# A change to a kernel

A Trainium2 kernel in raw Bass. Each change is traced through the code before it is run; then its result is given, and at the end why.

## The inputs

From the reference program:

~~~python
kernel_name = 'mk_lm_tower_d1_tok_ids256_r4_71a524'
~~~

The reference program's inputs, by name, type and shape:

~~~text
x: int32 [32, 512]
mask_BS_i0_1: int32 [32, 512]
itok_BS_0_299: int32 [32, 512]
L0_tok_skill_w: float32 [21]
L0_tok_skill_b: float32 [21]
L0_tok_att_w: float32 [21]
L0_tok_att_b: float32 [21]
L0_tok_mast_w: float32 [22]
L0_tok_mast_b: float32 [22]
L0_tok_proj_w: float32 [64, 64]
L0_tok_proj_b: float32 [64]
L0_attn_E: float32 [64, 256]
L0_attn_Dx: float32 [256, 64]
L0_attn_Dy: float32 [256, 64]
L0_ffn_gamma: float32 [64]
L0_ffn_beta: float32 [64]
L0_ffn_Wr: float32 [64, 8]
L0_ffn_br: float32 [8]
L0_ffn_W1: float32 [8, 64, 128]
L0_ffn_b1: float32 [8, 128]
L0_ffn_W2: float32 [8, 128, 64]
L0_ffn_b2: float32 [8, 64]
~~~

## The kernel

This version passes the check below. Parts that the changes do not touch are left out, as marked.

~~~python
from contextlib import ExitStack
import numpy as np
import concourse.bass as bass
from concourse import mybir
F32 = mybir.dt.float32
F16 = mybir.dt.float16
BF16 = mybir.dt.bfloat16
I32 = mybir.dt.int32
U32 = mybir.dt.uint32
ALU = mybir.AluOpType
ACT = mybir.ActivationFunctionType
AX_X = mybir.AxisListType.X
P = 128
B, S = 32, 512
C = S // P
J = B * C
D = 64
NS = 256
NK = NS // P
E = 8
HID = 128
NP = E // 2
# ... lines 23 to 25 left out
PIECES = 3
KF = NF * PIECES * PIECES
DECAY = 0.97
EPS = 1e-5
L1_EPS = 1e-12
RSQRT_SEED = float(0x5F3759DF)
OFF = [0, 512, 896, 1152]
WIDE = [S - P * sc for sc in range(C)]
CAUSAL = OFF[-1] + WIDE[-1]
GROUP = 8
NG = J // GROUP
# ... lines 37 to 40 left out
    def __init__(self, eng, sem, base=0):
        self.eng, self.sem, self.base, self.n = eng, sem, base, 0
# ... lines 43 to 45 left out
    def last(self):
        self.eng.wait_ge(self.sem, self.base + self.n)
def wait(eng, sem, value):
    if not isinstance(value, int) or value > 0:
        eng.wait_ge(sem, value)
def program(nc, x, r, skill_w, skill_b, att_w, att_b, mast_w, mast_b, proj_w, proj_b, Ea, Dx, Dy, gamma, beta,
            Wr, br, W1, b1, W2, b2, ident, masks, decays, out):
    with ExitStack() as ctx:
        def sb(name, shape, dt=F32):
            return ctx.enter_context(nc.sbuf_tensor(name, shape, dt))
        def sem(name):
            return ctx.enter_context(nc.semaphore(name))
        def scratch(name, shape, dt):
# ... lines 59 to 65 stand in the diff
        xi, ri = sb("xi", [J, P], I32), sb("ri", [J, P], I32)
        xf, rf = sb("xf", [J, P]), sb("rf", [J, P])
        ident_f, mask_sb = sb("ident_f", [P, P]), sb("mask_sb", [P, 2 * P])
        causal_f = mask_sb[:, P:2 * P]
        ident_h, ident_b = sb("ident_h", [P, P], F16), sb("ident_b", [P, P], BF16)
        upto_b = sb("upto_b", [P, P], BF16)
        dec = sb("dec", [P, 2 * C + E])
        fold_f = sb("fold_f", [P, D])
        skill_T, right_T = sb("skill_T", [P, J]), sb("right_T", [P, J])
        skill_row = sb("skill_row", [J, P], BF16)
        right_parts = sb("right_parts", [P, J, 4], BF16)
# ... lines 77 to 79 left out
        table = sb("table", [NF, D + NS])
        table_c, table_cT = sb("table_c", [NF, D]), sb("table_cT", [D, NF])
        table_m = sb("table_m", [NF, 1])
        table_p = sb("table_p", [NF, PIECES, D + NS], BF16)
# ... lines 84 to 90 stand in the diff
        bet_wide = sb("bet_wide", [D, P])
        w1_sb, w1g = sb("w1_sb", [D, E, HID]), sb("w1g", [D, E, HID])
        w1T = sb("w1T", [HID, E, D])
        w1_scale, w1_inv = sb("w1_scale", [HID, E]), sb("w1_inv", [HID, E])
        w1_p = sb("w1_p", [HID, 2, E, 2, D], F16)
        w1k = sb("w1k", [P, 2, E, HID], F16)
        b1_sb, b1T = sb("b1_sb", [E, HID]), sb("b1T", [HID, E])
        w2_sb = sb("w2_sb", [HID, E, D])
        b2_sb, b2_pair = sb("b2_sb", [NP, P]), sb("b2_pair", [P, NP])
        wr_sb, wr_g, wr_r = sb("wr_sb", [P, E]), sb("wr_g", [P, E]), sb("wr_r", [P, E])
        wr_p = sb("wr_p", [P, PIECES, E], BF16)
        br_sb = sb("br_sb", [P, E])
        attempts = sb("attempts", [P, J])
        valid, feat_t = sb("valid", [P, J]), sb("feat_t", [P, J])
        feat = sb("feat", [P, NF, J])
        feat_r = sb("feat_r", [P, NF, J])
        stat_h0 = sb("stat_h0", [P, J, 6])
        mean_h0, var_h0 = sb("mean_h0", [P, J]), sb("var_h0", [P, J])
# ... lines 109 to 115 stand in the diff
        feat_k = sb("feat_k", [P, J * P], BF16)
        same = sb("same", [P, 2, C * (S + P)], BF16)
        def over(array, at, *shape):
# ... lines 119 to 126 stand in the diff
        factor = over(same_flat, 0, 2, S)
        xs = over(parts_flat, 2 * S, NK, S)
        pm = over(parts_flat, 9 * S, CAUSAL)
        ub, ub_t = over(same_flat, 2 * S, C, D), over(same_flat, 2 * S + C * D, C, D)
        aT, a_sq, ones_d = sb("aT", [P, 2 * P]), sb("a_sq", [P, 2 * P]), sb("ones_d", [P, 2, 2])
        ys = over(parts_flat, 4 * S, NK, S)
# ... lines 133 to 139 left out
        x_p, xT = sb("x_p", [P, C, 2 * D], F16), [sb("xT_even", [P, S], F16), sb("xT_odd", [P, S], F16)]
# ... lines 141 to 144 left out
        wb = [over(skill_rows[:], E * S, NP, S), over(parts_flat, 12 * S, NP, S)]
        hid = over(skill_rows[:], 0, E, S)
        tm = over(skill_rows[:], (E + NP) * S, NP, S)
        half, acc = over(parts_flat, 6 * S, 2, S), over(parts_flat, 8 * S, S)
        o_sb = sb("o_sb", [P, C, D])
# ... lines 150 to 158 stand in the diff
        ids_ready, gammas_in, wide_beta = sem("ids_ready"), sem("gammas_in"), sem("wide_beta")
        pe_tok_T, pe_wT, pe_bias = sem("pe_tok_T"), sem("pe_wT"), sem("pe_bias")
        projT_in, pe_tab, tab_c_in, pe_tabT, tabT_in, pe_g, table_ready = (
# ... lines 162 to 175 stand in the diff
        pe_xT, pe_lg, pe_hid, pe_zz, pe_wT2, pe_fold = (
            sem("pe_xT"), sem("pe_lg"), sem("pe_hid"), sem("pe_zz"), sem("pe_wT2"), sem("pe_fold"))
        ac_off, ac_aT, ac_sq, ac_xh, ac_xT = sem("ac_off"), sem("ac_aT"), sem("ac_sq"), sem("ac_xh"), sem("ac_xT")
        ac_gelu, ac_tanh, ac_wT = sem("ac_gelu"), sem("ac_tanh"), sem("ac_wT")
# ... lines 180 to 199 left out
        def wide(ap, n):
            return ap.unsqueeze(2).to_broadcast([ap.shape[0], ap.shape[1], n])
# ... lines 202 to 208 left out
        def _(sp):
            sp.dma_start(xi[:], x.rearrange("b (c p) -> (b c) p", p=P)).then_inc(ld_x, 16)
            sp.dma_start(ri[:], r.rearrange("b (c p) -> (b c) p", p=P)).then_inc(ld_x, 16)
            sp.dma_start(ident_f[:], ident).then_inc(ld_c, 16)
            sp.dma_start(mask_sb[:], masks).then_inc(ld_c, 16)
            sp.dma_start(dec[:], decays).then_inc(ld_c, 16)
            sp.dma_start(proj_sb[:], proj_w).then_inc(ld_w, 16)
            sp.dma_start(projb[:], proj_b.unsqueeze(0)).then_inc(ld_w, 16)
            sp.wait_ge(zeroed, 1)
            sp.dma_start(s4[0:D3, 0:1], skill_w.unsqueeze(1)).then_inc(ld_w, 16)
            sp.dma_start(s4[D3:2 * D3, 1:2], att_w.unsqueeze(1)).then_inc(ld_w, 16)
            sp.dma_start(s4[2 * D3:D, 2:3], mast_w.unsqueeze(1)).then_inc(ld_w, 16)
            sp.dma_start(s4[0:D3, 3:4], skill_b.unsqueeze(1)).then_inc(ld_w, 16)
            sp.dma_start(s4[D3:2 * D3, 3:4], att_b.unsqueeze(1)).then_inc(ld_w, 16)
            sp.dma_start(s4[2 * D3:D, 3:4], mast_b.unsqueeze(1)).then_inc(ld_w, 16)
            sp.dma_start(dx_sb[:], Dx.rearrange("(k p) d -> p k d", p=P)).then_inc(ld_w, 16)
            sp.wait_ge(rows_ready, 1)
            sp.dma_start(skill_row_d, skill_row[:]).then_inc(st_rows, 16)
            sp.wait_ge(st_rows, 16)
            rows = skill_row_d.rearrange("j p -> (j p)").unsqueeze(0)
            n = J * P // 4
            for q in range(4):
                sp.dma_start(skill_rows[:, q * n:(q + 1) * n],
                             rows[:, q * n:(q + 1) * n].to_broadcast([P, n])).then_inc(ld_rows[q], 16)
            sp.wait_ge(table_ready, 1)
            sp.dma_start(table_d, table_p[:]).then_inc(st_table, 16)
            sp.wait_ge(st_table, 16)
            sp.wait_ge(table_zeroed, 1)
            for g in range(PIECES):
# ... lines 238 to 251 stand in the diff
                wait(sp, dv_x, 2 * b)
                row = factor_d[bass.ds(b, 1)].rearrange("o two t -> o (two t)")
                sp.dma_start(factor.rearrange("p two t -> p (two t)"), row.to_broadcast([P, 2 * S]))\
                  .then_inc(ld_factor, 16)
            def store(b):
                sp.wait_ge(dv_out, b + 1)
                sp.dma_start(out[bass.ds(b, 1)].rearrange("o (c p) d -> p (o c) d", p=P), o_sb[:]).then_inc(st_out, 16)
            def spread(b, side):
# ... lines 260 to 262 left out
                for n in range(2):
                    rows = w_d[side:side + 1].rearrange("o (q two) t -> o two q t", two=2)[:, n]
                    sp.dma_start(wb[side][n * D:(n + 1) * D], rows.to_broadcast([D, NP, S])).then_inc(ld_wb, 16)
            def turn(i, att, rt, done, ahead, side):
                if ahead:
                    load_factor(i + 1)
                if rt:
# ... lines 270 to 276 stand in the diff
            turn(3, True, True, False, True, 1)
            with sp.Fori(0, B // 2 - 3) as two:
                turn(2 * two + 4, True, True, True, True, 0)
                turn(2 * two + 5, True, True, True, True, 1)
# ... lines 281 to 286 left out
            sp.wait_ge(st_out, 16 * B)
        @block.gpsimd
        def _(pool):
            pool.memset(s4[:], 0.0).then_inc(zeroed, 1)
            pool.dma_start(gam2[0:D, :], gamma.unsqueeze(1)).then_inc(ld_w3, 16)
            pool.dma_start(gam2[D:P, :], gamma.unsqueeze(1)).then_inc(ld_w3, 16)
            pool.dma_start(bet[:], beta.unsqueeze(1)).then_inc(ld_w3, 16)
            pool.dma_start(wr_sb[0:D, :], Wr).then_inc(ld_w3, 16)
            pool.dma_start(wr_sb[D:P, :], Wr).then_inc(ld_w3, 16)
            pool.dma_start(br_sb[:], br.unsqueeze(0).to_broadcast([P, E])).then_inc(ld_w3, 16)
# ... lines 297 to 302 stand in the diff
                    pool.wait_ge(h0_in, NG)
                wait(pool, po_ub, b)
                pool.tensor_tensor(ub_t[:], h_of(b), wide(mean_h0[:, bass.ds(b * C, C)], D), ALU.subtract)\
                    .then_inc(po_in, 1)
            def weighted_input(b):
                wait(pool, pe_a, b)
                pool.wait_ge(po_in, b + 1)
                pool.tensor_tensor(ub[:], ub_t[:], wide(u_scale[:, bass.ds(b * C, C)], D), ALU.mult).then_inc(po_ub, 1)
            def z_scale(b):
                pool.wait_ge(dv_var_z, b + 1)
                pool.tensor_tensor(t_z[:, 3, :], t_z[:, 2, :], power[:], ALU.pow).then_inc(po_z_scale, 1)
            def centred(b):
                pool.wait_ge(dv_h, b + 1)
                wait(pool, po_xc, b)
                pool.tensor_tensor(h_scale[:], t_h[:, 2, :], power[:], ALU.pow).then_inc(po_h_scale, 1)
                pool.tensor_tensor(xc_t[:], h_of(b), wide(h_mean[:], D), ALU.subtract).then_inc(po_xt, 1)
# ... lines 319 to 321 left out
                pool.tensor_tensor(xc[:], xc_t[:], wide(h_scale[:], D), ALU.mult).then_inc(po_xc, 1)
            def centred_low(b):
                pool.wait_ge(ac_xh, b + 1)
                pool.tensor_tensor(x_p[:, :, D:2 * D], xc[:], x_p[:, :, 0:D], ALU.subtract).then_inc(po_xl, 1)
            def add_pairs(b, n):
                pool.wait_ge(dv_tm, NP * b + 2 * n + 2)
                wait(pool, po_acc, b)
                pool.tensor_tensor(half[:, n, :], tm[:, 2 * n, :], tm[:, 2 * n + 1, :], ALU.add).then_inc(po_half, 1)
            def add_halves(b):
                pool.wait_ge(po_half, 2 * b + 2)
                wait(pool, pe_fold, b)
                pool.tensor_tensor(acc[:], half[:, 0, :], half[:, 1, :], ALU.add).then_inc(po_acc, 1)
            def turn(i, att, res, rt, mlp, done, ahead, side):
# ... lines 335 to 343 left out
                    centred_input(i + 1)
                if res:
                    centred_low(i - 1)
                if ahead:
# ... lines 348 to 353 stand in the diff
            turn(1, True, True, False, False, False, True, 1)
            turn(2, True, True, True, False, False, True, 0)
            turn(3, True, True, True, True, False, True, 1)
            with pool.Fori(0, B // 2 - 3) as two:
                turn(2 * two + 4, True, True, True, True, True, True, 0)
                turn(2 * two + 5, True, True, True, True, True, True, 1)
# ... lines 360 to 364 left out
            add_pairs(B - 1, 1)
            add_halves(B - 1)
        @block.scalar
# ... lines 368 to 374 stand in the diff
            act.wait_ge(ld_c, 48)
            act.activation(tanh_g[:], dec[:, 0:C], ACT.Gelu)
            zeros = feat_parts[:].rearrange("p j n -> p (j n)").bitcast(F32).rearrange("p (a b) -> p a b", b=P)
            act.activation(zeros, ident_f[:].unsqueeze(1).to_broadcast([P, J // 2, P]), ACT.Copy, scale=0.0)\
               .then_inc(parts_zeroed, 1)
            def group(g, side):
                act.wait_ge(pe_h0, g + 1)
                act.activation(h_all[:, bass.ds(g * GROUP * D, GROUP * D)], h0_bank[side][:, :], ACT.Copy)\
                   .then_inc(h0_in, 1)
                for n in range(GROUP // 2 - 1):
                    act.wait_ge(pe_g2, (GROUP // 2) * g + n + 1)
                    for k in range(2):
                        pre = bank[2 + n][:, k * NS:(k + 1) * NS]
                        act.activation(pre, pre, ACT.Relu,
                                       accum_out=upd_sum[:, bass.ds(g * GROUP + 2 * n + k, 1)]).then_inc(sum_a, 1)
# ... lines 390 to 395 stand in the diff
                act.activation(pm[:, OFF[sc] + P:OFF[sc] + WIDE[sc]], n_bank[sc % 2][:, P:WIDE[sc]], ACT.Copy)\
                   .then_inc(ac_off, 1)
            def attn_T(b):
                act.wait_ge(pe_a, b + 1)
                wait(act, pe_y, NK * b)
                act.activation(aT[:], az[:, 0:2 * P], ACT.Copy).then_inc(ac_aT, 1)
# ... lines 402 to 404 left out
            def centred_high(b):
                act.wait_ge(po_xc, b + 1)
                wait(act, pe_xT, b)
                act.activation(x_p[:, :, 0:D], xc[:], ACT.Copy).then_inc(ac_xh, 1)
            def centred_T(b, side):
                act.wait_ge(pe_xT, b + 1)
                wait(act, pe_hid, E * (b - 1))
                act.activation(xT[side][:], ly_x, ACT.Copy).then_inc(ac_xT, 1)
            def gelu(b, e):
                if isinstance(b, int) and b + e == 0:
                    act.wait_ge(weights_in, 1)
                act.wait_ge(pe_hid, E * b + e + 1)
                wait(act, pe_zz, NP * (b - 1) + e // 2 + 1)
                act.activation(hid[:, e, :], h_bank[e % 2][:, :], ACT.Gelu, bias=b1T[:, e:e + 1],
                               scale=w1_scale[:, e:e + 1]).then_inc(ac_gelu, 1)
# ... lines 420 to 422 left out
            def weights_T(b):
                act.wait_ge(pe_wT2, b + 1)
                wait(act, st_w, 16 * b)
                wait(act, dv_tm, NP * (b - 1))
                act.activation(wT[:], ly_w[0:C * E, :], ACT.Copy).then_inc(ac_wT, 1)
            def z_copy(b):
                act.wait_ge(pe_z, b + 1)
                wait(act, dv_h, b)
                act.activation(zv_sb[:], az_zv, ACT.Copy).then_inc(ac_z, 1)
# ... lines 432 to 479 left out
        def _(dve):
            s = Steps(dve, dve_set)
            def op(instruction):
                s.done(instruction)
                s.last()
            def rsqrt(y, v, t, chain):
                chain.done(dve.tensor_scalar(y.bitcast(I32), v.bitcast(I32), -0.5, RSQRT_SEED, ALU.mult, ALU.add))
                for _ in range(3):
                    chain.last()
                    chain.done(dve.tensor_tensor(t, y, y, ALU.mult))
                    chain.last()
                    chain.done(dve.scalar_tensor_tensor(t, t, -0.5, v, ALU.mult, ALU.mult))
                    chain.last()
                    chain.done(dve.scalar_tensor_tensor(y, t, 1.5, y, ALU.add, ALU.mult))
# ... lines 494 to 510 left out
            dve.tensor_copy(ident_h[:], ident_f[:]).then_inc(ids_ready, 1)
            dve.tensor_copy(ident_b[:], ident_f[:]).then_inc(ids_ready, 1)
# ... lines 513 to 525 left out
            dve.tensor_tensor(right_parts[:, :, 3], feat_t[:], right_parts[:, :, 2], ALU.subtract).then_inc(tok_in, 1)
# ... lines 527 to 533 left out
            dve.tensor_scalar(table_c[:], table[:, 0:D], table_m[:, 0:1], None, ALU.subtract).then_inc(tab_c_in, 1)
# ... lines 535 to 543 left out
            def equal(b, side):
# ... lines 545 to 551 left out
                dve.tensor_tensor(own, own, upto_b[:].unsqueeze(1).to_broadcast([P, C, P]), ALU.mult)\
                   .then_inc(same_in, 1)
# ... lines 554 to 586 left out
            dve.nop().then_inc(feats_in, 1)
# ... lines 588 to 591 left out
            def group(g, side):
# ... lines 593 to 596 left out
                dve.wait_ge(pe_g2, (GROUP // 2) * (g + 1))
                for k in range(2):
                    at = g * GROUP + GROUP - 2 + k
                    pre = bank[5][:, k * NS:(k + 1) * NS]
                    dve.tensor_scalar(pre, pre, 0.0, None, ALU.max, ALU.add,
                                      accum_out=upd_sum[:, bass.ds(at, 1)]).then_inc(sum_v, 1)
                dve.wait_ge(h0_bn, GROUP * (g + 1))
                dve.tensor_copy(stat_h0[:, bass.ds(g * GROUP, GROUP), :], stat_g[:, side]).then_inc(h0_stats, 1)
# ... lines 605 to 609 left out
            with dve.Fori(1, NG // 2 - 1) as pair:
# ... lines 611 to 614 left out
            features(NG - 1, 1)
            group(NG - 2, 0)
            group(NG - 1, 1)
            dve.wait_ge(h0_stats, NG)
            dve.wait_ge(sum_v, 2 * NG)
            dve.wait_ge(sum_a, (GROUP - 2) * NG)
            mean(stat_h0, mean_h0[:], feat_t[:], s)
# ... lines 622 to 692 stand in the diff
                    dve.wait_ge(pe_pre, NK * b + k + 1)
                    dve.scalar_tensor_tensor(relu_b[:, k, :], n_bank[k][:, :], 0.0, factor[:, 1, :], ALU.max, ALU.mult)\
                       .then_inc(dv_relu, 1)
                for k in range(NK):
                    dve.wait_ge(dv_relu, NK * b + k + 1)
                    dve.tensor_tensor_scan(xs[:, k, :], factor[:, 0, :], relu_b[:, k, :], 0.0, ALU.mult, ALU.add)\
# ... lines 699 to 704 left out
            def finish(b):
                dve.wait_ge(pe_fold, b + 1)
                wait(dve, st_out, 16 * b)
                dve.tensor_tensor(o_sb[:], ly_y.rearrange("p (c d) -> p c d", c=C), h_of(b), ALU.add)\
# ... lines 709 to 712 left out
            def gate(b, half):
                dve.wait_ge(pe_y, 2 * b + half + 1)
# ... lines 715 to 732 left out
            def z_var(b, s):
                s.last()
                dve.scalar_tensor_tensor(t_z[:, 2, :], t_z[:, 1, :], EPS, t_z[:, 0, :], ALU.mult, ALU.add).then_inc(dv_var_z, 1)
# ... lines 736 to 740 left out
            def h_stats(b, s):
                s.last()
                dve.nop().then_inc(dv_passed, 1)
# ... lines 744 to 767 left out
            def largest(b, s):
                s.last()
                dve.nop().then_inc(dv_passed, 1)
                for c in range(C):
                    s.done(dve.max(top[:, c, :], lg[:, c, :]))
            def which(b, s):
                s.last()
                dve.tensor_tensor(gap[:], top[:, :, 0], top[:, :, 1], ALU.subtract).then_inc(dv_gap, 1)
# ... lines 776 to 791 left out
            def merge(b, s):
# ... lines 793 to 796 left out
                dve.tensor_tensor(w_flat[:, 0:C * E].rearrange("p (e c) -> p c e", c=C), pick[:, 0], pick[:, 1],
                                  ALU.add).then_inc(dv_w, 1)
            def weigh(b, q, side):
                dve.wait_ge(pe_zz, NP * b + q + 1)
# ... lines 801 to 805 left out
            def turn(i, att, res, rt, mlp, done, ahead, side):
# ... lines 807 to 826 left out
                if att:
                    diagonal(i, 2)
                if res:
# ... lines 830 to 835 stand in the diff
                    h_var(r, n)
                if rt:
                    which(t, m)
# ... lines 839 to 851 left out
                    scan(i + 1)
                if mlp:
                    weigh(k, 2, 1 - side)
# ... lines 855 to 870 stand in the diff
            turn(3, True, True, True, True, False, True, 1)
            with dve.Fori(0, B // 2 - 3) as two:
                turn(2 * two + 4, True, True, True, True, True, True, 0)
                turn(2 * two + 5, True, True, True, True, True, True, 1)
# ... lines 875 to 881 left out
        def _(pe):
            pe.wait_ge(ld_c, 48)
            pe.wait_ge(ints_f, 2)
            pe.transpose(bank[1][:, 0:P], xf[:], ident_f[:])
            pe.transpose(bank[1][:, P:2 * P], rf[:], ident_f[:]).then_inc(pe_tok_T, 1)
# ... lines 887 to 896 left out
            pe.transpose(bank[3][0:D, D:D + NF], table_c[:], ident_f[0:NF, 0:NF]).then_inc(pe_tabT, 1)
            pe.wait_ge(tabT_in, 1)
            pe.matmul(bank[3][0:NF, P:P + NS], table_cT[:], dxT[:], start=True, stop=True).then_inc(pe_g, 1)
            def count(b, side):
                pe.wait_ge(same_in, b + 1)
# ... lines 902 to 919 left out
            def group(g, side):
                pe.wait_ge(featT_in, g + 1)
                wait(pe, h0_bn, GROUP * (g - 1))
# ... lines 923 to 926 left out
                for n in range(GROUP // 2):
                    if n < GROUP // 2 - 1:
                        wait(pe, sum_a, (GROUP - 2) * g + (2 * n + 2 - (GROUP - 2)) if not isinstance(g, int) or g
                             else 0)
                    else:
                        wait(pe, sum_v, 2 * g)
                    for k in range(2):
                        last = pe.matmul(bank[2 + n][:, k * NS:(k + 1) * NS],
                                         feat_k[:, bass.ds((g * GROUP + 2 * n + k) * P, P)],
                                         table_k[:, D:D + NS], start=True, stop=True)
                    last.then_inc(pe_g2, 1)
            pe.wait_ge(feats_in, 1)
            pe.wait_ge(ld_table, 16 * PIECES * PIECES)
# ... lines 940 to 944 left out
            with pe.Fori(1, NG // 2 - 1) as pair:
                features(2 * pair + 1, 1)
                group(2 * pair, 0)
                features(2 * pair + 2, 0)
                group(2 * pair + 1, 1)
# ... lines 950 to 975 stand in the diff
                    pe.matmul(n_bank[k][:, :], table_k[:, D + k * P:D + (k + 1) * P],
                              feat_k[:, bass.ds(b * S, S)], start=True, stop=True).then_inc(pe_pre, 1)
            def scores(b, sc):
                if sc == 0:
                    pe.wait_ge(dv_x, NK * (b + 1))
# ... lines 981 to 983 left out
                for k in range(NK):
                    last = pe.matmul(n_bank[sc % 2][:, 0:WIDE[sc]], xs[:, k, sc * P:(sc + 1) * P],
                                     xs[:, k, sc * P:S], start=(k == 0), stop=(k == NK - 1))
                last.then_inc(pe_s, 1)
            def values(b):
# ... lines 989 to 995 left out
                def weights(half, sc):
                    rows = pm[:, OFF[sc]:OFF[sc] + WIDE[sc]]
# ... lines 998 to 1002 left out
                two, second = slice(0, 2 * P), slice(P, 2 * P)
                block(0, 0, two, True, False)
                block(1, 0, two, True, False)
                block(0, 1, second, False, False)
                block(1, 1, two, False, False)
# ... lines 1008 to 1010 left out
            def y_core(b):
                pe.wait_ge(ac_aT, b + 1)
                if isinstance(b, int) and b == 0:
                    pe.wait_ge(attn_w_in, 1)
                for k in range(NK):
                    for half in range(2):
                        rows = slice(half * D, (half + 1) * D)
                        last = pe.matmul(n_bank[half][:, k * 2 * P:(k + 1) * 2 * P], dyT[rows, k * P:(k + 1) * P],
                                         aT[rows, :], start=True, stop=True)
                        if k == NK - 1:
# ... lines 1021 to 1026 stand in the diff
                last.then_inc(pe_var, 1)
            def z_out(b, chunks):
                pe.wait_ge(dv_y, 2 * NK * (b + 1))
                for c in chunks:
                    for k in range(NK):
                        last = pe.matmul(az[:, c * D:(c + 1) * D], ys[:, k, c * P:(c + 1) * P], eT[:, k, :],
                                         start=(k == 0), stop=(k == NK - 1))
                if c == C - 1:
                    last.then_inc(pe_z, 1)
            def centred_T(b):
                pe.wait_ge(po_xl, b + 1)
                wait(pe, dv_w, b)
                wait(pe, ac_wT, b)
                wait(pe, dv_out, b - 2)
                for c in range(C):
                    last = pe.transpose(ly_x[:, c * P:(c + 1) * P], x_p[:, c, :], ident_h[:])
# ... lines 1043 to 1049 stand in the diff
                    last = pe.matmul(ly[:, c * n:(c + 1) * n], xT[side][:, c * P:(c + 1) * P],
# ... lines 1051 to 1056 stand in the diff
                pe.matmul(h_bank[e % 2][:, :], w1k[:, 1, e, :], xT[side][:], start=False, stop=True).then_inc(pe_hid, 1)
            def expert_out(b, q):
                pe.wait_ge(ac_gelu, E * b + 2 * q + 2)
                wait(pe, dv_tm, NP * b + q - 1)
# ... lines 1061 to 1063 left out
            def weights_T(b):
                pe.wait_ge(dv_w, b + 1)
                wait(pe, dv_out, b - 2)
                pe.transpose(ly_w, w_flat[:], ident_f[:]).then_inc(pe_wT2, 1)
            def fold(b):
                pe.wait_ge(po_acc, b + 1)
                if isinstance(b, int):
# ... lines 1071 to 1077 left out
            def turn(i, att, res, rt, mlp, done, ahead, side):
# ... lines 1079 to 1120 left out
                if att:
                    z_out(i, range(C // 2, C))
                if mlp:
                    expert_out(k, 2)
# ... lines 1125 to 1138 stand in the diff
            turn(3, True, True, True, True, False, True, 1)
            with pe.Fori(0, B // 2 - 3) as two:
                turn(2 * two + 4, True, True, True, True, True, True, 0)
                turn(2 * two + 5, True, True, True, True, True, True, 1)
# ... lines 1143 to 1151 left out
def constants():
    row, col = np.arange(P)[:, None], np.arange(P)[None, :]
    t = (np.arange(P)[:, None] + P * np.arange(C)[None, :]).astype(np.float64)
    decays = np.concatenate([DECAY ** (-1.0 - t), EPS * DECAY ** (-2.0 * t), np.tile(np.arange(E), (P, 1))], axis=1)
# ... lines 1156 to 1173 left out
~~~

## The check

Each version is built for the chip and then run in the instruction-level simulator with its race detector on. The run must end, and the outputs must be finite and agree with the reference within bounds. A version can fail by a data race, a semaphore race, a deadlock, NaN or inf, wrong values, a read of memory that it has not written, or a refusal by the build. The simulator fills memory that was never written with NaN and refuses most reads of bytes that still belong to an earlier tile. The race detector takes semaphore waits and drains, with what follows from them, as order. Queue order serves between TensorE's matmuls and transposes, except in the row-tile case below; on another engine it does not order a compute instruction's write after an earlier compute instruction's read, whatever the distance. It also counts as data races, when nothing orders them, two engines on one PSUM bank and 32-partition quadrant, reads included; two matmuls from different row tiles of one tiling mode into one bank and quadrant; and two Pool instructions in which different Q7 cores both read or both write the same 16 partitions, the cores being counted from each operand's start partition. A wait on an engine's compute instruction covers its earlier compute instructions. Most reads of SBUF or PSUM bytes last written under another tensor's name are refused, padding included.

## Change 1, to the kernel above

~~~diff
--- before.py
+++ after.py
@@ -59,7 +59,6 @@
             return nc.dram_tensor(name, shape, dt, kind="Internal").ap()
         bank = [ctx.enter_context(nc.psum_tensor(f"bank{n}", [P, 512], F32)) for n in range(8)]
         skill_row_d = scratch("skill_row_d", (J, P), BF16)
-        upd_d = scratch("upd_d", (J, 2, P), F32)
         factor_d = scratch("factor_d", (B, 2, S), F32)
         w_d = scratch("w_d", (2, E, S), F32)
         table_d = scratch("table_d", (NF, PIECES, D + NS), BF16)
@@ -84,7 +83,7 @@
         table_r = sb("table_r", [NF, D + NS])
         table_k = sb("table_k", [P, D + NS], BF16)
         dx_sb, dxT = sb("dx_sb", [P, NK, D]), sb("dxT", [D, NS])
-        dy_sb, dyT = sb("dy_sb", [P, NK, D]), sb("dyT", [P, NS])
+        dyT = sb("dyT", [P, NS])
         dy_two = sb("dy_two", [P, NK, 2, D])
         e_sb, eT, e_mean = sb("e_sb", [D, NS]), sb("eT", [P, NK, D]), sb("e_mean", [P, NK])
         gam2, bet = sb("gam2", [P, 1]), sb("bet", [D, 1])
@@ -109,7 +108,8 @@
         rstd, u_scale = sb("rstd", [P, J]), sb("u_scale", [P, J])
         newton = sb("newton", [P, J])
         stat_g = sb("stat_g", [P, 2, GROUP, 6])
-        upd_sum, upd_T = sb("upd_sum", [P, J]), sb("upd_T", [J, 2, P])
+        upd_sum = sb("upd_sum", [P, J])
+        first, power_j = sb("first", [B, P]), sb("power_j", [P, J])
         h_all = sb("h_all", [P, J * D])
         skill_rows = sb("skill_rows", [P, J * P], BF16)
         feat_parts = sb("feat_parts", [P, J, P], BF16)
@@ -119,8 +119,9 @@
             n = int(np.prod(shape))
             flat = array.bitcast(F32)[:, at:at + n]
             return flat.rearrange("p (a b) -> p a b", a=shape[0]) if len(shape) == 2 else flat
-        row_u, row_w, row_nz, row_any, row_one, row_d, row_rstd, row_zero = (
-            over(skill_rows[0:B, :], n * S, S) for n in range(8))
+        row_w, row_nz, row_any, row_one, row_d, row_zero = (over(skill_rows[0:B, :], n * S, S) for n in range(6))
+        row_past = over(skill_rows[0:B, :], 6 * S, S + 1)
+        row_u, row_rstd = bank[6][0:B, :], bank[2][0:B, :]
         parts_flat = feat_parts[:].rearrange("p j n -> p (j n)")
         same_flat = same[:].rearrange("p side n -> p (side n)")
         relu_b = over(parts_flat, 0, NK, S)
@@ -150,9 +151,11 @@
         ld_x, ld_c, ld_w, ld_w2 = sem("ld_x"), sem("ld_c"), sem("ld_w"), sem("ld_w2")
         ld_w3 = sem("ld_w3")
         ld_rows = [sem(f"ld_rows{n}") for n in range(4)]
-        ld_table, ld_row_u, ld_factor = sem("ld_table"), sem("ld_row_u"), sem("ld_factor")
-        st_rows, st_table, st_upd, st_factor, st_out = (sem("st_rows"), sem("st_table"), sem("st_upd"),
-                                                        sem("st_factor"), sem("st_out"))
+        ld_table, ld_factor = sem("ld_table"), sem("ld_factor")
+        st_rows, st_table, st_factor, st_out = sem("st_rows"), sem("st_table"), sem("st_factor"), sem("st_out")
+        pool_set, first_set, rows_set, ones_set = sem("pool_set"), sem("first_set"), sem("rows_set"), sem("ones_set")
+        pe_ed, ac_ed, pe_row, ac_row = sem("pe_ed"), sem("ac_ed"), sem("pe_row"), sem("ac_row")
+        var_in, router_in, scale_steps, pe_w1T = sem("var_in"), sem("router_in"), sem("scale_steps"), sem("pe_w1T")
         zeroed, table_zeroed, w_zeroed = sem("zeroed"), sem("table_zeroed"), sem("w_zeroed")
         st_w, ld_wb = sem("st_w"), sem("ld_wb")
         ints_f, rows_ready = sem("ints_f"), sem("rows_ready")
@@ -162,14 +165,14 @@
             sem("projT_in"), sem("pe_tab"), sem("tab_c_in"), sem("pe_tabT"), sem("tabT_in"), sem("pe_g"),
             sem("table_ready"))
         parts_in, pe_parts, weights_in = sem("parts_in"), sem("pe_parts"), sem("weights_in")
-        dve_set, attn_w_in, dy_in = sem("dve_set"), sem("attn_w_in"), sem("dy_in")
+        dve_set, attn_w_in = sem("dve_set"), sem("attn_w_in")
         tok_in = sem("tok_in")
         same_raw, same_in, pe_counts = sem("same_raw"), sem("same_in"), sem("pe_counts")
         feats_in, pe_featT, featT_in = sem("feats_in"), sem("pe_featT"), sem("featT_in")
         pe_h0, pe_g2 = sem("pe_h0"), sem("pe_g2")
         h0_in, sum_a, sum_v, h0_stats = sem("h0_in"), sem("sum_a"), sem("sum_v"), sem("h0_stats")
         h0_bn, parts_zeroed = sem("h0_bn"), sem("parts_zeroed")
-        upd_in, pe_updT, updT_in = sem("upd_in"), sem("pe_updT"), sem("updT_in")
+        upd_in, pe_updT = sem("upd_in"), sem("pe_updT")
         factors_in, scales_in = sem("factors_in"), sem("scales_in")
         pe_pre, pe_s, pe_a, pe_y, pe_var, pe_z = (sem("pe_pre"), sem("pe_s"), sem("pe_a"), sem("pe_y"), sem("pe_var"),
                                                   sem("pe_z"))
@@ -238,14 +241,9 @@
                 for piece in range(PIECES):
                     row = NF * (PIECES * g + piece)
                     sp.dma_start(table_k[row:row + NF, :], table_d[:, g, :]).then_inc(ld_table, 16)
-            sp.wait_ge(updT_in, 1)
-            sp.dma_start(upd_d, upd_T[:]).then_inc(st_upd, 16)
-            sp.wait_ge(st_upd, 16)
-            for n, row in enumerate((row_u, row_rstd)):
-                sp.dma_start(row.rearrange("b (c p) -> b c p", p=P),
-                             upd_d[:, n, :].rearrange("(b c) p -> b c p", c=C)).then_inc(ld_row_u, 16)
             sp.wait_ge(factors_in, 1)
             sp.dma_start(factor_d[:, 0, :], row_nz).then_inc(st_factor, 16)
+            sp.wait_ge(factors_in, 2)
             sp.dma_start(factor_d[:, 1, :], row_w).then_inc(st_factor, 16)
             sp.wait_ge(st_factor, 32)
             def load_factor(b):
@@ -270,7 +268,6 @@
                     spread(i - 2, side)
                 if done:
                     store(i - 4)
-            load_factor(0)
             turn(0, True, False, False, True, 0)
             turn(1, True, False, False, True, 1)
             turn(2, True, True, False, True, 0)
@@ -297,6 +294,32 @@
             pool.memset(w_flat[:], 0.0).then_inc(w_zeroed, 1)
             pool.memset(power[:], -0.5).then_inc(pool_steps, 1)
             pool.wait_ge(pool_steps, 1)
+            pool.wait_ge(zeroed, 1)
+            pool.memset(power_j[:], -0.5).then_inc(pool_set, 1)
+            pool.memset(first[:], 0.0).then_inc(pool_set, 1)
+            pool.memset(ones_d[:], 0.0).then_inc(pool_set, 1)
+            pool.wait_ge(pool_set, 3)
+            pool.memset(first[0:1, :], 1.0).then_inc(first_set, 1)
+            pool.wait_ge(first_set, 1)
+            for top_half, cols in ((0, (0, 1)), (1, (1, 0))):
+                for n, col in enumerate(cols):
+                    pool.memset(ones_d[top_half * D:(top_half + 1) * D, n, col:col + 1], 1.0 / D).then_inc(ones_set, 1)
+                    pool.wait_ge(ones_set, 2 * top_half + n + 1)
+            pool.wait_ge(same_in, B)
+            pool.memset(row_zero, 0.0).then_inc(rows_set, 1)
+            pool.memset(row_one[:, 0:3], DECAY / L1_EPS).then_inc(rows_set, 1)
+            pool.memset(row_past[:, 0:1], 0.0).then_inc(rows_set, 1)
+            pool.wait_ge(rows_set, 3)
+            def input_scales():
+                pool.wait_ge(var_in, 1)
+                pool.tensor_scalar(u_scale[:], var_h0[:], 1.0 + EPS, EPS * EPS, ALU.mult, ALU.add)\
+                    .then_inc(scale_steps, 1)
+                pool.wait_ge(scale_steps, 1)
+                pool.tensor_tensor(u_scale[:], u_scale[:], power_j[:], ALU.pow).then_inc(scale_steps, 1)
+                pool.wait_ge(scale_steps, 2)
+                scales = u_scale[:].rearrange("p (b c) -> p b c", c=C)
+                pool.tensor_tensor(scales, scales, dec[:, 0:C].unsqueeze(1).to_broadcast([P, B, C]), ALU.mult)\
+                    .then_inc(scales_in, 1)
             def centred_input(b):
                 if isinstance(b, int) and b == 0:
                     pool.wait_ge(scales_in, 1)
@@ -348,6 +371,7 @@
                     weighted_input(i + 1)
                 if mlp:
                     add_pairs(i - 3, 0)
+            input_scales()
             centred_input(0)
             weighted_input(0)
             turn(0, True, False, False, False, False, True, 0)
@@ -368,7 +392,8 @@
         def _(act):
             act.dma_start(w1_sb[:], W1.rearrange("e d h -> d e h")).then_inc(ld_w2, 16)
             act.dma_start(b1_sb[:], b1).then_inc(ld_w2, 16)
-            act.dma_start(dy_sb[:], Dy.rearrange("(k p) d -> p k d", p=P)).then_inc(ld_w2, 16)
+            for n in range(2):
+                act.dma_start(dy_two[:, :, n, :], Dy.rearrange("(k p) d -> p k d", p=P)).then_inc(ld_w2, 16)
             act.dma_start(e_sb[:], Ea).then_inc(ld_w2, 16)
             act.dma_start(w2_sb[:], W2.rearrange("e h d -> h e d")).then_inc(ld_w2, 16)
             act.dma_start(b2_sb[:], b2.rearrange("(q two) d -> q (two d)", two=2)).then_inc(ld_w2, 16)
@@ -390,6 +415,12 @@
             with act.Fori(0, NG // 2) as pair:
                 group(2 * pair, 0)
                 group(2 * pair + 1, 1)
+            act.wait_ge(pe_ed, 1)
+            act.activation(eT[:].rearrange("p k d -> p (k d)"), bank[5][:, P:2 * P], ACT.Copy).then_inc(ac_ed, 1)
+            act.activation(dyT[:], bank[4][:, 0:NS], ACT.Copy).then_inc(ac_ed, 1)
+            for n, rows in enumerate((bank[3], bank[7])):
+                act.wait_ge(pe_row, n + 1)
+                act.activation(factor[:, n, :], rows[:, :], ACT.Copy).then_inc(ac_row, 1)
             def off_diagonal(b, sc):
                 act.wait_ge(dv_diag, C * b + sc + 1)
                 wait(act, pe_a, b)
@@ -622,71 +653,73 @@
             s.last()
             variance(stat_h0, var_h0[:], feat_t[:], s)
             s.last()
+            dve.nop().then_inc(var_in, 1)
             op(dve.tensor_scalar(feat_t[:], var_h0[:], EPS, None, ALU.add))
             rsqrt(rstd[:], feat_t[:], newton[:], s)
             s.last()
             dve.tensor_tensor(upd_sum[:], upd_sum[:], rstd[:], ALU.mult).then_inc(upd_in, 1)
-            dve.wait_ge(pe_updT, 1)
-            dve.tensor_copy(upd_T[:].rearrange("j two p -> j (two p)"), bank[1][:, 0:2 * P]).then_inc(updT_in, 1)
             def power_of_two(scale, inverse):
                 op(dve.tensor_scalar(scale, scale, 1e-30, None, ALU.max))
                 op(dve.tensor_scalar(scale.bitcast(I32), scale.bitcast(I32), EXP_MASK, None, ALU.bitwise_and))
                 op(dve.reciprocal(inverse, scale))
-            dve.wait_ge(ld_w2, 16 * 6)
+            dve.wait_ge(ld_w2, 16 * 7)
             dve.wait_ge(ld_w3, 16 * 6)
-            op(dve.tensor_copy(dy_two[:, :, 0, :], dy_sb[:]))
-            dve.tensor_copy(dy_two[:, :, 1, :], dy_sb[:]).then_inc(dy_in, 1)
-            dve.tensor_scalar(w1g[:], w1_sb[:], gam2[0:D, 0:1], None, ALU.mult).then_inc(gammas_in, 1)
             op(dve.memset(bet_wide[:], 0.0))
             dve.tensor_scalar(bet_wide[:], bet_wide[:], bet[:, 0:1], None, ALU.add).then_inc(wide_beta, 1)
-            op(dve.tensor_scalar(wr_g[:], wr_sb[:], gam2[:, 0:1], None, ALU.mult))
-            op(dve.tensor_copy(wr_p[:, 0, :], wr_g[:]))
-            op(dve.tensor_tensor(wr_r[:], wr_g[:], wr_p[:, 0, :], ALU.subtract))
-            op(dve.tensor_copy(wr_p[:, 1, :], wr_r[:]))
-            op(dve.tensor_tensor(wr_p[:, 2, :], wr_r[:], wr_p[:, 1, :], ALU.subtract))
-            op(dve.memset(ones_d[:], 0.0))
-            for half, cols in ((0, (0, 1)), (1, (1, 0))):
-                for n, col in enumerate(cols):
-                    op(dve.memset(ones_d[half * D:(half + 1) * D, n, col:col + 1], 1.0 / D))
-            dve.wait_ge(pe_bias, 1)
-            op(dve.tensor_copy(b1T[:], bank[5][:, 16:24]))
-            op(dve.tensor_copy(b2_pair[:], bank[5][:, 24:24 + NP]))
-            op(dve.tensor_tensor(b1T[:], b1T[:], bank[5][:, 0:E], ALU.add))
-            op(dve.tensor_tensor(br_sb[:], br_sb[:], bank[5][:, E:2 * E], ALU.add))
-            op(dve.tensor_copy(eT[:].rearrange("p k d -> p (k d)"), bank[5][:, P:2 * P]))
+            grow = DECAY / L1_EPS
+            dve.wait_ge(rows_set, 3)
+            dve.wait_ge(pe_updT, 1)
+            op(dve.tensor_scalar(row_nz, row_u, 0.0, None, ALU.is_gt))
+            op(dve.tensor_tensor_scan(row_any, row_nz, row_zero, 0.0, ALU.max, ALU.add))
+            op(dve.tensor_scalar(row_w, row_u, grow, DECAY, ALU.mult, ALU.min))
+            op(dve.scalar_tensor_tensor(row_w[:, 3:S], row_any[:, 0:S - 3], DECAY, row_w[:, 3:S], ALU.mult, ALU.max))
+            op(dve.tensor_scalar(row_one[:, 3:S], row_any[:, 0:S - 3], -grow, grow, ALU.mult, ALU.add))
+            op(dve.tensor_tensor_scan(row_past[:, 1:S + 1], row_one, row_w, 0.0, ALU.mult, ALU.add))
+            op(dve.scalar_tensor_tensor(row_d, row_past[:, 0:S], DECAY, row_u, ALU.min, ALU.add))
+            op(dve.tensor_scalar(row_d, row_d, L1_EPS, None, ALU.max))
+            op(dve.reciprocal(row_w, row_d))
+            op(dve.tensor_scalar(row_nz, row_w, DECAY, None, ALU.mult))
+            dve.nop().then_inc(factors_in, 1)
+            dve.wait_ge(pe_updT, 2)
+            dve.tensor_tensor(row_w, row_w, row_rstd, ALU.mult).then_inc(factors_in, 1)
+            dve.tensor_scalar(w1g[:], w1_sb[:], gam2[0:D, 0:1], None, ALU.mult).then_inc(gammas_in, 1)
+            dve.wait_ge(ac_ed, 2)
             op(dve.tensor_reduce(e_mean[:], eT[:], AX_X, ALU.add))
             op(dve.tensor_scalar(e_mean[:], e_mean[:], 1.0 / D, None, ALU.mult))
             op(dve.tensor_tensor(eT[:], eT[:], wide(e_mean[:], D), ALU.subtract))
-            op(dve.tensor_copy(dyT[:], bank[4][:, 0:NS]))
             dve.nop().then_inc(attn_w_in, 1)
-            grow = DECAY / L1_EPS
-            op(dve.memset(row_zero, 0.0))
-            op(dve.memset(row_one, 0.0))
-            op(dve.memset(row_d[:, 0:1], 0.0))
-            dve.wait_ge(ld_row_u, 32)
-            op(dve.tensor_scalar(row_w, row_u, 1.0 / L1_EPS, 1.0, ALU.mult, ALU.min))
-            op(dve.tensor_scalar(row_nz, row_u, 0.0, None, ALU.is_gt))
-            op(dve.tensor_tensor_scan(row_any, row_nz, row_zero, 0.0, ALU.max, ALU.add))
-            op(dve.tensor_copy(row_one[:, 3:S], row_any[:, 0:S - 3]))
-            op(dve.tensor_tensor(row_w, row_w, row_one, ALU.max))
-            op(dve.tensor_scalar(row_one, row_one, -grow, grow, ALU.mult, ALU.add))
-            op(dve.tensor_tensor_scan(row_any, row_one, row_w, 0.0, ALU.mult, ALU.add))
-            op(dve.tensor_scalar(row_d[:, 1:S], row_any[:, 0:S - 1], 1.0, DECAY, ALU.min, ALU.mult))
-            op(dve.tensor_tensor(row_d, row_d, row_u, ALU.add))
-            op(dve.tensor_scalar(row_d, row_d, L1_EPS, None, ALU.max))
-            op(dve.reciprocal(row_w, row_d))
-            op(dve.tensor_scalar(row_nz, row_w, DECAY, None, ALU.mult))
-            dve.tensor_tensor(row_w, row_w, row_rstd, ALU.mult).then_inc(factors_in, 1)
-            w1T_ps = bank[6][:, :].rearrange("h (e d) -> h e d", e=E)
-            op(dve.tensor_reduce(w1_scale[:], w1T_ps, AX_X, ALU.max, apply_absolute_value=True))
-            power_of_two(w1_scale[:], w1_inv[:])
-            op(dve.tensor_tensor(w1T[:], w1T_ps, wide(w1_inv[:], D), ALU.mult))
-            op(dve.tensor_copy(w1_p[:, 0, :, 0, :], w1T[:]))
-            op(dve.tensor_copy(w1_p[:, 0, :, 1, :], w1T[:]))
-            op(dve.tensor_tensor(w1_p[:, 1, :, 0, :], w1T[:], w1_p[:, 0, :, 0, :], ALU.subtract))
-            dve.tensor_copy(w1_p[:, 1, :, 1, :], w1_p[:, 1, :, 0, :]).then_inc(parts_in, 1)
+            def router_weights():
+                op(dve.tensor_scalar(wr_g[:], wr_sb[:], gam2[:, 0:1], None, ALU.mult))
+                op(dve.tensor_copy(wr_p[:, 0, :], wr_g[:]))
+                op(dve.tensor_tensor(wr_r[:], wr_g[:], wr_p[:, 0, :], ALU.subtract))
+                op(dve.tensor_copy(wr_p[:, 1, :], wr_r[:]))
+                op(dve.tensor_tensor(wr_p[:, 2, :], wr_r[:], wr_p[:, 1, :], ALU.subtract))
+                dve.wait_ge(pe_bias, 1)
+                op(dve.tensor_copy(b1T[:], bank[5][:, 16:24]))
+                op(dve.tensor_copy(b2_pair[:], bank[5][:, 24:24 + NP]))
+                op(dve.tensor_tensor(b1T[:], b1T[:], bank[5][:, 0:E], ALU.add))
+                op(dve.tensor_tensor(br_sb[:], br_sb[:], bank[5][:, E:2 * E], ALU.add))
+                dve.nop().then_inc(router_in, 1)
+            def expert_parts():
+                dve.wait_ge(pe_w1T, 1)
+                w1T_ps = bank[6][:, :].rearrange("h (e d) -> h e d", e=E)
+                op(dve.tensor_reduce(w1_scale[:], w1T_ps, AX_X, ALU.max, apply_absolute_value=True))
+                power_of_two(w1_scale[:], w1_inv[:])
+                op(dve.tensor_tensor(w1T[:], w1T_ps, wide(w1_inv[:], D), ALU.mult))
+                op(dve.tensor_copy(w1_p[:, 0, :, 0, :], w1T[:]))
+                op(dve.tensor_copy(w1_p[:, 0, :, 1, :], w1T[:]))
+                op(dve.tensor_tensor(w1_p[:, 1, :, 0, :], w1T[:], w1_p[:, 0, :, 0, :], ALU.subtract))
+                dve.tensor_copy(w1_p[:, 1, :, 1, :], w1_p[:, 1, :, 0, :]).then_inc(parts_in, 1)
+            def expert_weights():
+                dve.wait_ge(pe_parts, 1)
+                op(dve.tensor_copy(w1k[:, 0].rearrange("p e h -> p (e h)"), bank[2][:, :].bitcast(F16)))
+                dve.tensor_copy(w1k[:, 1].rearrange("p e h -> p (e h)"), bank[4][:, :].bitcast(F16))\
+                   .then_inc(weights_in, 1)
             def scan(b):
-                dve.wait_ge(ld_factor, 16 * (b + 1))
+                if isinstance(b, int) and b == 0:
+                    dve.wait_ge(ac_row, 2)
+                else:
+                    dve.wait_ge(ld_factor, 16 * b)
                 wait(dve, pe_s, C * b)
                 wait(dve, dv_y, 2 * NK * b)
                 for k in range(NK):
@@ -830,6 +863,12 @@
                     h_stats(r, n)
                 if att:
                     diagonal(i, 3)
+                if isinstance(i, int) and i == 0:
+                    router_weights()
+                if isinstance(i, int) and i == 1:
+                    expert_parts()
+                if isinstance(i, int) and i == 2:
+                    expert_weights()
                 if res:
                     h_halves(r, n)
                     h_parts(r, n)
@@ -855,16 +894,6 @@
                     weigh(k, 3, 1 - side)
                 assert n.n in (0, N_RES) and m.n in (0, N_MLP), (n.n, m.n)
             scan(0)
-            op(dve.tensor_scalar(feat_t[:], var_h0[:], 1.0 + EPS, EPS * EPS, ALU.mult, ALU.add))
-            rsqrt(u_scale[:], feat_t[:], newton[:], s)
-            s.last()
-            op(dve.tensor_tensor(u_scale[:].rearrange("p (b c) -> p b c", c=C),
-                                 u_scale[:].rearrange("p (b c) -> p b c", c=C),
-                                 dec[:, 0:C].unsqueeze(1).to_broadcast([P, B, C]), ALU.mult))
-            dve.nop().then_inc(scales_in, 1)
-            dve.wait_ge(pe_parts, 1)
-            op(dve.tensor_copy(w1k[:, 0].rearrange("p e h -> p (e h)"), bank[2][:, :].bitcast(F16)))
-            dve.tensor_copy(w1k[:, 1].rearrange("p e h -> p (e h)"), bank[3][:, :].bitcast(F16)).then_inc(weights_in, 1)
             turn(0, True, False, False, False, False, True, 0)
             turn(1, True, True, False, False, False, True, 1)
             turn(2, True, True, True, False, False, True, 0)
@@ -950,26 +979,47 @@
             features(NG - 1, 1)
             group(NG - 2, 0)
             group(NG - 1, 1)
-            pe.wait_ge(upd_in, 1)
-            pe.transpose(bank[1][:, 0:P], upd_sum[:], ident_f[:])
-            pe.transpose(bank[1][:, P:2 * P], rstd[:], ident_f[:]).then_inc(pe_updT, 1)
-            pe.wait_ge(ld_w2, 16 * 6)
-            pe.wait_ge(ld_w3, 16 * 6)
-            pe.wait_ge(wide_beta, 1)
-            for e in range(E):
-                pe.matmul(bank[5][:, e:e + 1], w1_sb[:, e, :], bet[:], start=True, stop=True)
-            pe.matmul(bank[5][:, E:2 * E], bet_wide[:], wr_sb[0:D, :], start=True, stop=True)
-            pe.transpose(bank[5][:, 16:24], b1_sb[:], ident_f[0:E, 0:E])
-            pe.transpose(bank[5][:, 24:24 + NP], b2_sb[:], ident_f[0:NP, 0:NP])
+            pe.wait_ge(ld_w2, 16 * 7)
+            pe.wait_ge(sum_a, (GROUP - 2) * NG)
+            pe.wait_ge(sum_v, 2 * NG)
             for k in range(NK):
                 pe.transpose(bank[5][:, P + k * D:P + (k + 1) * D], e_sb[:, k * P:(k + 1) * P], ident_f[0:D, 0:D])
-            pe.wait_ge(dy_in, 1)
             for k in range(NK):
-                pe.transpose(bank[4][:, k * P:(k + 1) * P], dy_two[:, k].rearrange("p two d -> p (two d)"), ident_f[:])
-            pe.wait_ge(gammas_in, 1)
-            for e in range(E):
-                last = pe.transpose(bank[6][:, e * D:(e + 1) * D], w1g[:, e, :], ident_f[0:D, 0:D])
-            last.then_inc(pe_bias, 1)
+                last = pe.transpose(bank[4][:, k * P:(k + 1) * P], dy_two[:, k].rearrange("p two d -> p (two d)"),
+                                    ident_f[:])
+            last.then_inc(pe_ed, 1)
+            pe.wait_ge(upd_in, 1)
+            for values_t, rows in ((upd_sum, row_u), (rstd, row_rstd)):
+                for c in range(C):
+                    last = pe.transpose(rows[:, c * P:(c + 1) * P], values_t[:].rearrange("p (b c) -> p c b", c=C)[:, c],
+                                        ident_f[:])
+                last.then_inc(pe_updT, 1)
+            def biases():
+                pe.wait_ge(ld_w3, 16 * 6)
+                for e in range(E):
+                    pe.matmul(bank[5][:, e:e + 1], w1_sb[:, e, :], bet[:], start=True, stop=True)
+                pe.wait_ge(wide_beta, 1)
+                pe.matmul(bank[5][:, E:2 * E], bet_wide[:], wr_sb[0:D, :], start=True, stop=True)
+                pe.transpose(bank[5][:, 16:24], b1_sb[:], ident_f[0:E, 0:E])
+                pe.transpose(bank[5][:, 24:24 + NP], b2_sb[:], ident_f[0:NP, 0:NP]).then_inc(pe_bias, 1)
+            def first_factor():
+                pe.wait_ge(first_set, 1)
+                pe.wait_ge(factors_in, 1)
+                pe.matmul(bank[3][:, :], first[:], row_nz, start=True, stop=True).then_inc(pe_row, 1)
+                pe.wait_ge(factors_in, 2)
+                pe.matmul(bank[7][:, :], first[:], row_w, start=True, stop=True).then_inc(pe_row, 1)
+            def expert_T():
+                pe.wait_ge(gammas_in, 1)
+                for e in range(E):
+                    last = pe.transpose(bank[6][:, e * D:(e + 1) * D], w1g[:, e, :], ident_f[0:D, 0:D])
+                last.then_inc(pe_w1T, 1)
+            def expert_parts_T():
+                pe.wait_ge(parts_in, 1)
+                for part, target in enumerate((bank[2], bank[4])):
+                    for e in range(E):
+                        last = pe.transpose(target[:, :].bitcast(F16)[:, e * P:(e + 1) * P],
+                                            w1_p[:, part, e].rearrange("h u d -> h (u d)"), ident_h[:])
+                last.then_inc(pe_parts, 1)
             def update(b):
                 for k in range(NK):
                     wait(pe, dv_y, 2 * NK * b + NK * (k - 1))
@@ -1021,6 +1071,8 @@
                             last.then_inc(pe_y, 1)
             def attn_var(b):
                 pe.wait_ge(ac_sq, b + 1)
+                if isinstance(b, int) and b == 0:
+                    pe.wait_ge(ones_set, 4)
                 for n in range(2):
                     last = pe.matmul(az[:, C * D + 2 * n:C * D + 2 * n + 2], a_sq[:, n * P:(n + 1) * P], ones_d[:, n, :],
                                      start=True, stop=True)
@@ -1043,7 +1095,7 @@
                 last.then_inc(pe_xT, 1)
             def logits(b, side):
                 if isinstance(b, int) and b == 0:
-                    pe.wait_ge(weights_in, 1)
+                    pe.wait_ge(router_in, 1)
                 pe.wait_ge(ac_xT, b + 1)
                 n = PIECES * E
                 for c in range(C):
@@ -1051,6 +1103,8 @@
                                      wr_p[:].rearrange("p k e -> p (k e)"), start=True, stop=True)
                 last.then_inc(pe_lg, 1)
             def hidden(b, e, side):
+                if isinstance(b, int) and b + e == 0:
+                    pe.wait_ge(weights_in, 1)
                 pe.wait_ge(ac_xT, b + 1)
                 wait(pe, ac_gelu, E * b + e - 1)
                 pe.matmul(h_bank[e % 2][:, :], w1k[:, 0, e, :], xT[side][:], start=True, stop=False)
@@ -1125,14 +1179,12 @@
                     expert_out(k, 3)
                 if res:
                     logits(r, 1 - side)
-            pe.wait_ge(updT_in, 1)
+                if isinstance(i, int) and i == 1:
+                    expert_parts_T()
             update(0)
-            pe.wait_ge(parts_in, 1)
-            for part in range(2):
-                for e in range(E):
-                    last = pe.transpose(bank[2 + part][:, :].bitcast(F16)[:, e * P:(e + 1) * P],
-                                        w1_p[:, part, e].rearrange("h u d -> h (u d)"), ident_h[:])
-            last.then_inc(pe_parts, 1)
+            biases()
+            first_factor()
+            expert_T()
             turn(0, True, False, False, False, False, True, 0)
             turn(1, True, True, False, False, False, True, 1)
             turn(2, True, True, True, False, False, True, 0)
~~~

### Trace

1. The diff, hunk by hunk.
- DRAM `upd_d`, `dy_sb` and `upd_T` go; `first` [32,128] and `power_j` come.
- `row_*` views are re-laid in `skill_rows[0:B]`; `row_past` is at 6·S with 513 floats; `row_u` = `bank[6][0:B]`, `row_rstd` = `bank[2][0:B]`.
- Semaphores are added (`pool_set` … `pe_w1T`) and removed (`ld_row_u`, `st_upd`, `dy_in`, `updT_in`).
- SP: the `upd_d` round trip goes; `factors_in` is waited at 1 and 2; `load_factor(0)` goes.
- Pool: memsets of `power_j`, `first`, `ones_d` and the rows; `input_scales` writes `u_scale`.
- ACT: two DMAs fill `dy_two`; copies from banks 5, 4, 3, 7 into `eT`, `dyT`, `factor`.
- DVE: new factor arithmetic; three helpers moved into turns 0, 1, 2; `scan` waits change.
- PE: transposes into banks 5, 4, 6, 2; `biases`, `first_factor`, `expert_T`, `expert_parts_T`; new waits in `attn_var`, `logits`, `hidden`.

2. Counts. `ld_w2`: w1, b1, two of Dy, Ea, W2, b2 make 7 DMAs, 112 = `16 * 7`. `ld_factor`: the first load is now `load_factor(1)`, giving 16; `scan(1)` waits 16, `scan(16)` 256, `scan(31)` 496. `ones_set` reaches 4, `rows_set` 3, `ac_ed` 2. All agree with their waits.

3. Does `load_factor(1)` overwrite `factor` too early? It waits `dv_x >= 2`, set by `scan(0)`, which begins with `dve.wait_ge(ac_row, 2)`. Both ACT copies precede it.

4. Can `factors_in` reach 1 before `row_nz` lands? The increment is on a `dve.nop()`, and the Trainium skill, "PSUM — Partial Sum Buffer", warns that a nop is no completion signal. Here `op(...)` ends in `s.last()`, a wait on the write itself, so the nop follows completion. `var_in` and `router_in` have the same wait before them. The second increment sits on the `tensor_tensor` that follows the nop.

5. Pool writes. `first[0:1]` follows `pool_set >= 3`; each `ones_d` memset is followed by its own wait; the row memsets end in `rows_set >= 3`. `input_scales` chains through `scale_steps` 1 and 2. The three `pool_set` memsets use operands from partition 0, so each core keeps its own 16 partitions. `row_zero`, `row_one[:, 0:3]` and `row_past[:, 0:1]` overwrite `skill_rows` after `same_in >= 32`, an increment on the last DVE instruction of `equal(31)`, which covers the earlier DVE reads. The readers inside `equal` are left out. Are `dec` and `var_h0` loaded for Pool? `var_in` follows DVE's write of `var_h0`, downstream of PE's `ld_c >= 48`; that chain holds.

6. Who writes each row before its read? `row_nz`, `row_any`, `row_w` and `row_d` are written whole by DVE in order, each under `op`. `row_one` columns 0:3 come from Pool, 3:512 from DVE. `row_past` column 0 comes from Pool, 1:513 from the scan. No unwritten byte is read. Each DVE instruction has at most one PSUM tensor input.

7. Values. Old weight w = max(min(u/L1, 1), one); new `row_w` = DECAY·w. Old state s_t = a·s + w, so the new state is DECAY·s_t by linearity. Then min(DECAY·s, DECAY) + u equals the old `row_d`. Columns 0:3 of a hold `grow` in both. The transpose of `upd_sum` viewed "p c b" at chunk c gives [32,128] into columns c·128, the old "b (c p)" layout. `first` has row 0 at 1.0, so the matmul spreads batch 0's row to 128 partitions, as `load_factor(0)` did.

8. Banks 5 and 4 before `pe_ed`. PE waits `sum_a >= 96` and `sum_v >= 32` first, which closes ACT on banks 2 to 4 and DVE on bank 5. The ACT copies wait `pe_ed`, DVE waits `ac_ed >= 2`. The bank 6 and bank 2 transposes wait `upd_in`, which follows `h0_stats` and `sum_a`. The assignment of `h0_bank` is left out, so ACT's `h0_in` reads cannot be placed against bank 6.

9. Bank 5 in `biases`. ACT runs `act.activation(eT..., bank[5][:, P:2 * P], ACT.Copy).then_inc(ac_ed, 1)` on all 128 partitions. PE then writes `bank[5][:, e:e + 1]`, also all 128 partitions. What orders the read before the write? PE's waits after `pe_ed` are:
- `upd_in`: DVE increments it before any wait on `ac_ed`; its ACT knowledge is `sum_a`, older than the copy.
- `update(0)`: `wait(pe, dv_y, 0 + 2·(k−1))` gives −2 and 0, both skipped. The printed hunk goes straight to the matmul.
- `ld_w3 >= 96`: Pool DMAs from the start.
The eight matmuls are issued before `wide_beta`. `wide_beta` itself is incremented before `dve.wait_ge(ac_ed, 2)`, and DVE has waited only on DMA semaphores since `upd_in`. No path leads from `ac_ed` to PE here. The columns differ (0:28 against 128:256), but the same PSUM page states that disjoint columns of one bank and quadrant still collide, and the check counts two engines on one bank and quadrant as a race. In the old code the bank 5 writes of the biases and the `e_sb` transposes all preceded `pe_bias`, and DVE alone read them afterwards. The pair is unordered on every schedule.

10. `update(0)` also lost `pe.wait_ge(updT_in, 1)`. It writes `n_bank[0]` and `n_bank[1]`, whose banks are left out. Should they include bank 2, 4 or 6, the write would meet the `row_rstd`, `dyT` or `row_u` reads unordered. The old code wrote banks 2 and 3 after `update(0)` for the parts, and this cannot be settled from the printed lines.

11. `first_factor`. Bank 3 is written after `factors_in >= 1`, downstream of `sum_a`; bank 7 after `factors_in >= 2`. ACT reads each after `pe_row`. `factor` overlays `same`, last read by `count`, which precedes the `pe_row` matmuls on PE; the wait on `pe_row` covers them.

12. `expert_T` overwrites bank 6, holding `row_u`. `gammas_in` is incremented by an instruction after all `row_u` reads, each completed under `op`. Safe. Bank 6 then stays live until DVE's turn 1, bank 5 until turn 0's `router_weights`, and banks 2 and 4 are written at the end of PE's turn 1. Whether `az`, `ly`, `h_bank` or `n_bank` share them is left out.

13. Cycles. PE's `logits(0)` in turn 1 needs `router_in` from DVE's turn 0. `expert_parts_T` needs `parts_in` from DVE's turn 1, given after `diagonal(1, 3)`, which needs PE work earlier in turn 1. `hidden(0, 0)` in turn 3 needs `weights_in` from DVE's turn 2. Pool's `input_scales` needs only `var_in`. None of these waits points backwards.

14. Weighing. Counts, values, first writes and wait cycles close on printed lines. The read of bank 5 by ACT and the `biases` matmuls into bank 5 have no semaphore path between them, which holds whatever the timing and falls before turn 0. The possible faults of steps 8, 10 and 12 are of the same kind. The forecast is a data race on PSUM bank 5 between ScalarE and TensorE.

Verdict before the run: it fails with a data race (chance of passing: 9 in 100).

### Result

The version failed with a data race.

~~~text
PsumBankConflict: PSUM bank conflict (core 0): PE WRITE(bank5) and the earlier Activation READ(bank5) both use PSUM bank 5, partitions 0-31, and nothing orders them: the earlier instruction is Activation instruction #122 and engine PE is only synchronized with Activation instructions through #121.
Prior Instruction I-688 : ACT Activation wait:S[pe_ed]>=1 out=[dt.float32@eT_set:[[128, 128], [1, 128]]] in=[dt.float32@bank5_set+128:[[512, 128], [1, 128]], 0, 1, 0] func=ActivationFunctionType.Copy  update:S[ac_ed]++1
Current Instruction I-3827 :  PE Matmult wait:S[ld_w3]>=96 out=[dt.float32@bank5_set:[[512, 128], [1, 1]]] in=[dt.float32@bet_set:[[1, 64], [1, 1]], dt.float32@w1_sb_set:[[1024, 64], [1, 128]]] start_tensor_calc=True stop_tensor_calc=True tile_size=(64, 128) tile_position=(0, 0) 
~~~

## Trying a fix

Step 9 of the trace found this fault. I-688 is the `eT` copy that reads bank 5 and carries `ac_ed`; I-3827 is the first `w1_sb` matmul in `biases`, waiting only for `ld_w3` at 96. ScalarE's synchronized bound of 121 stops just before copy #122. PE needs its own wait on `ac_ed`.

~~~diff
--- before.py
+++ after.py
@@ -996,4 +996,5 @@
                 last.then_inc(pe_updT, 1)
             def biases():
+                pe.wait_ge(ac_ed, 2)
                 pe.wait_ge(ld_w3, 16 * 6)
                 for e in range(E):
~~~

The wait precedes every bank 5 write in `biases`, so the `eT` copy is complete first. The value 2 counts both copies, leaves no later `ac_ed` increment, and also closes the bank 4 read. Both copies need only `pe_ed`, which PE gives earlier, so no cycle arises. The remaining risk is a fault that the first stop hid in the turns, where the assignments of `az`, `ly` and `h_bank` are left out. A pass is the likelier outcome. Chance of passing: 83 in 100.

The patched version passed the check.

The run confirms that the wait on `ac_ed` closes the bank 5 race and that nothing hidden behind it fails the check; the patched version was not run on a chip. It cures the fault. The count 1 covers the bank 5 read; 2 also holds the bias matmuls behind the `dyT` copy, which the bank 5 fault does not need. Bank 4 was already covered: `expert_parts_T` waits `parts_in`, which follows `dve.wait_ge(ac_ed, 2)`. No other place needs mending.

## Why change 1 failed

The rule comes from the check and from the Trainium skill, "PSUM — Partial Sum Buffer": accesses by two engines to one bank and quadrant need an order between them, whatever their columns. In the kernel before the change PE made all of these bank 5 writes first, and VectorE read them after `dve.wait_ge(pe_bias, 1)`. On a chip that page gives error status 1004 and mostly wrong reads when the two overlap in time; whether the overlap occurs was not run.

The trace in hindsight. Step 9 decided it. Steps 8 and 10 wrongly left open what the printed lines settle. Step 8: in `group` the ScalarE copies from `h0_bank` come before the last `sum_a` increment in the same queue, so PE's wait `sum_a >= 96` covers them whatever their bank. Step 10: in the first kernel `update(0)` is unordered against VectorE's reads of banks 4, 5 and 6, and the parts' writes to banks 2 and 3 are unordered against `scan(0)`'s reads, so its passing already keeps `n_bank` off those banks. Step 9's remark that VectorE waited only on DMA semaphores overlooks its wait on its own `dve_set`, which adds no path from ScalarE. Steps 5, 12 and 13 rested on left-out lines: the readers in `equal`, the banks behind `az`, `ly` and `h_bank`, and most of the calls inside `turn`. Step 14's claim that the wait cycles close on printed lines is therefore too strong. For `n_bank`, the argument on step 10 answers step 12 too. The patched version adds only the `ac_ed` wait in `biases()`, after `update(0)`, and passed, so for the check it has none of the possible faults of steps 8, 10 and 12, and step 5's doubt and step 13's wait order are settled likewise.

To carry over. When a PSUM read moves to another engine, or matmuls move to after such a read, list every access by another engine to the same bank and quadrant, reads and disjoint columns included, and find what orders it against the moved access: a semaphore wait or a drain, or what follows from them.
